# A change to a kernel

A Trainium2 kernel in raw Bass. Each change is traced through the code before it is run; then its result is given, and at the end why.

## The inputs

The reference program's inputs, by name, type and shape:

~~~text
x: float32 [16, 256, 512]
cond_2048: float32 [16, 512]
L0_cond_Wq: float32 [256, 256]
L0_cond_Wo: float32 [256, 256]
L2_cond_W_ih: float32 [512, 1536]
L2_cond_W_hh: float32 [512, 1536]
L2_cond_b_ih: float32 [1536]
L2_cond_b_hh: float32 [1536]
L3_cond_Wq: float32 [256, 256]
L3_cond_Wk: float32 [256, 256]
L3_cond_Wv: float32 [256, 256]
L3_cond_b: float32 [1]
~~~

## The kernel

This version passes the check below. Parts that the changes do not touch are left out, as marked.

~~~python
from contextlib import ExitStack
import math
import concourse.bass as bass
# ... lines 4 to 9 stand in the diff
P = 128
B, C, T = 16, 256, 512
CC, TC = C // P, T // P
TAPS = 16
PAD = TAPS - 1
GATES = 3
NEG = -1e20
H0, D0 = 8, 32
H3, D3 = 16, 16
QW = 32
# ... lines 20 to 26 stand in the diff
class Counts:
    def __init__(self, eng, s, pairs):
# ... lines 29 to 33 left out
def active(s, off):
    return not isinstance(s, int) or 0 <= s + off <= LAST
# ... lines 36 to 39 left out
        for par in range(2):
# ... lines 41 to 43 left out
class Ring:
    def __init__(self, tasks, taken, banks):
        self.tasks, self.taken, self.banks = tasks, taken, banks
    def bank(self, n):
        return self.banks[n % len(self.banks)]
    def bank_of(self, kind, idx=0):
        return self.bank(next(i for i, t in enumerate(self.tasks) if t[1] == kind and t[2] == idx))
    def at(self, slot):
        return [(n, t) for n, t in enumerate(self.tasks) if t[0] == slot]
    def free(self, eng, s, n):
        m = n - len(self.banks)
        while True:
# ... lines 56 to 60 left out
            if active(s, off):
                wait(eng, self.taken[kind], (s + off) * per + idx + 1)
                return
            m -= len(self.banks)
class Arena:
    def __init__(self, whole):
        self.whole, self.at = whole, 0
    def take(self, shape, dt):
# ... lines 69 to 75 stand in the diff
    n = TC * TC * GATES * P
    view = g.region[:, 0:4 * n].bitcast(F32).rearrange("p (w k j g f) -> p w k j g f", w=2, k=TC, j=TC, g=GATES)
# ... lines 78 to 81 left out
def setup_part(nc, g):
    with ExitStack() as ctx:
        sb = lambda name, shape, dt: ctx.enter_context(nc.sbuf_tensor(name, shape, dt))
# ... lines 85 to 93 stand in the diff
        bias_loaded, bias_ready, bias_stored = sem("setup_bias_loaded"), sem("setup_bias_ready"), sem("setup_bias_stored")
        zeroed = sem("ident_zeroed")
        ident_ready = sem("ident_ready")
        chain = sem("setup_chain")
        rows_ready = sem("rows_ready")
        condT_ready = sem("condT_ready")
        condT_taken = sem("condT_taken")
        rows_stored = sem("rows_stored")
        block = ctx.enter_context(nc.Block())
# ... lines 103 to 118 stand in the diff
            pool.memset(g.ident[:, :], 0.0).then_inc(zeroed, 1)
            pool.wait_ge(zeroed, 1)
            pool.affine_select(out=g.ident[:, :], in_=g.ident[:, :], compare_op=ALU.not_equal, fill=1.0,
                               base=0, pattern=[[-1, P]], channel_multiplier=1).then_inc(ident_ready, 1)
# ... lines 123 to 150 stand in the diff
            dve.wait_ge(bias_loaded, 32)
            link(dve.tensor_copy(bias_b[:, 0, :], bias_f[:, :]))
            link(dve.tensor_tensor(bias_f[:, :], bias_f[:, :], bias_b[:, 0, :], ALU.subtract))
            link(dve.tensor_copy(bias_b[:, 1, :], bias_f[:, :]))
            dve.tensor_tensor(bias_b[:, 2, :], bias_f[:, :], bias_b[:, 1, :], ALU.subtract).then_inc(bias_ready, 1)
def l0_part(nc, g):
    scale = 1.0 / math.sqrt(D0)
    SLOTS = 16
    AT = {"mtb": 1, "q1": 3, "v1": 5, "mta": 10, "q0": 11, "v0": 13, "out": 15, "reciprocal": 5, "sums": 10}
# ... lines 160 to 162 left out
    with ExitStack() as ctx:
        sb = lambda name, shape, dt: ctx.enter_context(nc.sbuf_tensor(name, shape, dt))
        sem = lambda name: ctx.enter_context(nc.semaphore("l0_" + name))
        probs = sb("l0_probs", [P, 4, 2, T], F32)
        xin = sb("l0_xin", [P, CC, T], F32)
        xres = sb("l0_xres", [P, CC, T], F32)
        mask_bc = sb("l0_mask_bc", [P, T], F32)
        qu = sb("l0_qu", [P, T], F32)
        kq = sb("l0_kq", [P, 2, CC, T], F32)
# ... lines 172 to 185 left out
        w_raw = xres
        pairs, o_ps, d_ps = g.exp_ps + [g.bank45], g.bank[6], g.bank[7]
        w_loaded, w_turned, w_taken = sem("w_loaded"), sem("w_turned"), sem("w_taken")
# ... lines 189 to 196 left out
        taken = {k: sem(k + "_taken") for k in kinds}
# ... lines 198 to 203 left out
        for slot in range(SLOTS):
# ... lines 205 to 209 left out
        tasks = Ring(order, taken, pairs)
# ... lines 211 to 283 left out
            def step(s, par):
                if active(s, 1):
                    set_masks(0, "mta", s + 1)
                    set_masks(1, "mtb", s + 1)
# ... lines 288 to 314 left out
            def evac_sums(s, par, grp):
                wait(act, o_done, SEGS * s + 4 * (grp + 1))
                wait(act, ready["out"], s - 1)
                act.activation(ctx_sb[:, par, grp, :], o_ps[:, :], ACT.Copy).then_inc(o_taken, 1)
# ... lines 319 to 413 left out
        def _(pe):
# ... lines 415 to 505 left out
            def step(s, par):
                for slot in range(SLOTS):
                    products(s, par, slot)
                    for n, (_, kind, idx, off, per) in tasks.at(slot):
                        if kind not in ("st", "max") and active(s, off):
                            tasks.free(pe, s, n)
                            task(s, par, n, kind)
                    seg = slot // 2 - 1
                    part = denominators if slot % 2 else weighted_sums
                    if seg >= 0 and active(s, 0):
                        part(s, par, seg)
                    if seg < 0 and active(s, -1):
                        part(s - 1, 1 - par, SEGS - 1)
            pipeline(pe, step, LAST + 1)
def gru_part(nc, g):
    G2 = 2 * P
    HALF = B
    SWAP = [(i + HALF) % QW for i in range(QW)]
    with ExitStack() as ctx:
        sb = lambda name, shape, dt: ctx.enter_context(nc.sbuf_tensor(name, shape, dt))
        sem = lambda name: ctx.enter_context(nc.semaphore("gru_" + name))
# ... lines 527 to 541 left out
        r_in, n_in, z_in = sem("r_ready"), sem("n_ready"), sem("z_ready")
# ... lines 543 to 553 stand in the diff
            sp.wait_ge(setup, 3)
            for j in range(TC):
                sp.dma_start(h_swap[QW * j:QW * j + HALF, :], g.cond[:, j * P:j * P + P]).then_inc(h0_loaded, 16)
# ... lines 557 to 563 left out
        def _(pool):
# ... lines 565 to 573 left out
            def add(t, p):
# ... lines 575 to 577 left out
                else:
                    count = pool.snap(pool.to_reg(t + 1))
# ... lines 580 to 583 left out
            def pair_steps(pair, par, more=True):
                if more:
                    stage(pair + 1, 1 - par)
                for p in range(2):
                    add(2 * pair + p, p)
            def chunk(n, last=False):
# ... lines 590 to 595 stand in the diff
            chunk(0)
            with pool.Fori(1, CHUNKS - 1) as n:
# ... lines 598 to 608 left out
        def _(pe):
# ... lines 610 to 629 left out
            def recur(t, p, par):
                wait(pe, hT_ready, t)
                rows = HALF if p == 0 else QW
# ... lines 633 to 643 left out
            def step(pair, par, more):
                for p in range(2):
                    t = 2 * pair + p
                    recur(t, p, par)
                    parts = [(pair + 1, 1 - par, (6 * p + i) // 4, ((6 * p + i) % 4,)) for i in range(6)] if more else []
                    for part in parts[0:4]:
                        feed(*part)
                    turn(t)
                    for part in parts[4:6]:
                        feed(*part)
# ... lines 654 to 657 left out
        def _(act):
            def step(pair, par, more):
                for p in range(2):
                    t = 2 * pair + p
                    wait(act, r_in, t + 1)
                    wait(act, m_done, t)
                    act.activation(r_sb[:, :], r_ps[par][:, 0:P], ACT.Sigmoid).then_inc(r_done, 1)
                    wait(act, a_done, t + 1)
                    wait(act, h_done, t)
                    act.activation(n_sb[:, :], a_ps[:, 0:P], ACT.Tanh).then_inc(n_done, 1)
                    wait(act, z_in, t + 1)
                    wait(act, e_done, t)
                    act.activation(z_sb[:, :], z_ps[par][:, 0:P], ACT.Sigmoid).then_inc(z_done, 1)
            loop(act, step)
        @block.vector
        def _(dve):
            dve.memset(ones[:, :], 1.0).then_inc(ones_ready, 1)
            dve.wait_ge(h0_loaded, 64)
            def conv_tap(n, m):
                k, tt = m // TC, m % TC
# ... lines 678 to 682 left out
                else:
                    wait(dve, conv_done, CONV * n + m - TC + 1)
# ... lines 685 to 691 stand in the diff
                    wait(dve, n_in, t + 1)
                    wait(dve, r_done, t + 1)
                    dve.tensor_tensor(m_sb[:, :], gates[:, P:2 * P], r_sb[:, :], ALU.mult).then_inc(m_done, 1)
                    wait(dve, m_done, t + 1)
                    wait(dve, n_done, t)
                    dve.tensor_tensor(a_ps[:, 0:P], gates[:, 0:P], m_sb[:, :], ALU.add).then_inc(a_done, 1)
                    wait(dve, n_done, t + 1)
                    wait(dve, swap_done, t)
                    dve.tensor_tensor(d_sb[:, :], h_swap[:, :], n_sb[:, :], ALU.subtract).then_inc(d_done, 1)
                    wait(dve, d_done, t + 1)
                    wait(dve, z_done, t + 1)
                    dve.tensor_tensor(e_sb[:, :], d_sb[:, :], z_sb[:, :], ALU.mult).then_inc(e_done, 1)
                    wait(dve, e_done, t + 1)
                    wait(dve, t_ready, t)
                    dve.tensor_tensor(h_sb[:, :], n_sb[:, :], e_sb[:, :], ALU.add).then_inc(h_done, 1)
                    wait(dve, h_done, t + 1)
                    wait(dve, t_ready, t + 1)
                    wait(dve, added, t - 1)
                    dve.tensor_copy(hT[:, 1 - p, :, (1 - p) * HALF:(1 - p) * HALF + HALF],
                                    t_ps[:, 0:P].rearrange("f (j q b) -> f j q b", q=2, b=B)[:, :, p, :]).then_inc(hT_ready, 1)
# ... lines 712 to 757 stand in the diff
        out_sb = sb("l3_out", [P, 2, T], F32)
        w_raw = l3_raw_weights(g)
        exp_ps, ring, o_ps = g.exp_ps, [g.bank[4], g.bank[5], g.bank[7]], g.bank[6]
        w_turned, w_taken, const_ready = sem("w_turned"), sem("w_taken"), sem("const_ready")
        v_const, o_const = sem("v_const"), sem("o_const")
        mask_loaded = sem("mask_loaded")
        stack_loaded = [sem("stack_lo_loaded"), sem("stack_hi_loaded")]
        q_stored, k_stored = sem("q_stored"), sem("k_stored")
        mrow_stored, mrow_loaded = sem("mrow_stored"), [sem("mrow_lo_loaded"), sem("mrow_hi_loaded")]
# ... lines 767 to 769 left out
        kinds = ("max", "xn", "q", "k", "v", "mta", "mtb")
# ... lines 771 to 779 stand in the diff
        xs_in = sem("xs_in")
        order = []
        for slot in range(SLOTS):
# ... lines 783 to 787 left out
        tasks = Ring(order, taken, ring)
        block = ctx.enter_context(nc.Block())
# ... lines 790 to 814 stand in the diff
            def store_parts(w, stored, made):
                wait(sp, part3_done, made)
# ... lines 817 to 824 left out
            def load_x3(s, grp, stored, count):
                wait(sp, x3_stored, stored)
                wait(sp, out_stored[grp % 2], count)
                rows = g.x3_dram[bass.ds(s, 1), GH * D3 * grp:GH * D3 * (grp + 1), :].rearrange("o r n -> (o r) n")
# ... lines 829 to 838 left out
            L = 16 * LOADS
            PAIRS = [(1, 0), (1, 2), (16, 0), (2, 2), (2, 3), (2, 4), (2, 5), (2, 6), (L, L), (L, 2 * L), (16, 16), (32, 32),
                     (32, 48), (32, 16), (4, 0), (4, 1), (4, 2), (4, 3), (4, -4), (4, -3), (4, -2), (4, -1), (64, 0),
                     (32, -32), (2, 7), (128, -128), (128, -64), (16 * STORES, 48 * STORES), (32, 0)]
            def step(s, par):
                n = Counts(sp, s, PAIRS)
                if active(s, 2):
# ... lines 846 to 852 stand in the diff
                    sp.dma_start(den_c[:, :], g.den_dram.rearrange("h (a n) -> (h a) n", n=DEN)).then_inc(den_read, 16)
# ... lines 854 to 878 left out
                if active(s, 2):
                    store_parts(0, k_stored, n(2, 6))
                    wait(sp, q_stored, n(16 * STORES, 48 * STORES))
                    wait(sp, k_stored, n(16 * STORES, 48 * STORES))
# ... lines 883 to 889 stand in the diff
                    store_out(s - 1, 2, n(4, -1))
                    store_out(s - 1, 3, n(4, 0))
                if active(s, 0):
                    store_den(2, n(4, 3))
# ... lines 894 to 904 stand in the diff
            def split_max(n, kind, need):
                wait(pool, mp1_done, n + 1)
                wait(pool, taken[kind], need)
                pool.tensor_tensor(max_parts[:, 1, :], neg_max[:, :], max_parts[:, 0, :], ALU.subtract).then_inc(mp_chain, 1)
                wait(pool, mp_chain, 2 * n + 1)
                pool.tensor_tensor(neg_max[:, :], neg_max[:, :], max_parts[:, 0, :], ALU.subtract).then_inc(mp_chain, 1)
                wait(pool, mp_chain, 2 * n + 2)
                pool.tensor_tensor(max_parts[:, 2, :], neg_max[:, :], max_parts[:, 1, :], ALU.subtract).then_inc(mp_done, 1)
            def finish(s, grp):
                wait(pool, rden_loaded[grp % 2], 16 * (2 * s + grp // 2 + 1))
                wait(pool, o_taken, 4 * s + grp + 1)
                pool.tensor_tensor(o_sb[:, grp, :], o_sb[:, grp, :], rden_bc[:, grp % 2, :], ALU.mult).then_inc(weighted, 1)
                wait(pool, weighted, 4 * s + grp + 1)
                wait(pool, x3_loaded[grp % 2], 32 * (2 * s + grp // 2 + 1))
# ... lines 919 to 928 stand in the diff
                if active(s, 2):
                    split(2 * (s + 2))
                if active(s, -1):
                    finish(s - 1, 0)
                    finish(s - 1, 1)
                if active(s, 2):
                    split(2 * (s + 2) + 1)
                if active(s, -1):
                    finish(s - 1, 2)
                if active(s, 1):
                    split_max(2 * (s + 1), "mta", s + 2)
                if active(s, -1):
                    finish(s - 1, 3)
            pipeline(pool, step, LAST + 1)
        @block.scalar
        def _(act):
            def evac_max(n, kind, need):
# ... lines 946 to 969 stand in the diff
                        act.activation(xs[:, :, :], g.xT[:, :, bass.ds(s + 2, 1), :].rearrange("p k o t -> p k (o t)"), ACT.Copy)\
                           .then_inc(xs_in, 1)
                    if slot - AT["xn"] in (0, 1) and active(s, 2):
                        idx = slot - AT["xn"]
                        wait(act, ready["xn"], 2 * (s + 2) + idx + 1)
                        wait(act, ready["v"], 2 * (s + 1))
                        wait(act, x3_stored, 16 * (s + 1))
# ... lines 977 to 1004 stand in the diff
                        idx = slot - AT["v"]
                        wait(act, ready["v"], 2 * (s + 1) + idx + 1)
                        wait(act, pv_done, SEGS * s)
# ... lines 1008 to 1013 stand in the diff
            dve.memset(o_ps[:, :], 0.0).then_inc(o_const, 1)
            for n in range(3):
                dve.wait_ge(w_turned, n + 1)
                if n < 2:
                    dve.tensor_copy(w_sb[:, n, :, :].rearrange("p c (r h) -> p c r h", h=H3),
                                    g.bank[n].rearrange("p (c h r) -> p c r h", c=CC, h=H3)).then_inc(w_taken, 1)
                else:
                    dve.tensor_copy(w_sb[:, n, :, :], g.bank[n].rearrange("p (c o) -> p c o", c=CC)).then_inc(w_taken, 1)
            def step(s, par):
                for slot in range(SLOTS):
                    for n, (_, kind, idx, off, per) in tasks.at(slot):
# ... lines 1025 to 1033 stand in the diff
                               .then_inc(taken["max"], 1)
                        if kind == "k":
# ... lines 1036 to 1049 stand in the diff
            pe.wait_ge(g.l3_w_loaded, 48)
            for n in range(3):
                for m in range(CC):
                    for c in range(CC):
# ... lines 1054 to 1059 stand in the diff
            def scores(s, par, slot):
                seg, hp = slot // 2, slot % 2
# ... lines 1062 to 1075 stand in the diff
                wait(pe, exp_done, SLOTS * s + 2 * seg + 2)
                if seg == 0:
                    wait(pe, taken["v"], 2 * (s + 1))
                if kt == 0:
                    wait(pe, o_taken, 4 * s + grp)
                for j in range(GH):
                    last = pe.matmul(o_ps[QW * j:QW * j + VW, :], v_sb[:, par, kt, GH * grp + j, :],
                                     probs[:, 2 * (seg % 2) + j // 2, j % 2, :], start=(kt == 0), stop=(kt == TC - 1))
                last.then_inc(pv_done, 1)
# ... lines 1085 to 1095 stand in the diff
                        last = pe.transpose(out[:, k * P:k * P + P], xs[:, k, idx * P:idx * P + P], g.ident[:, :])
                if kind in ("q", "k"):
                    wait(pe, taken["xn"], 2 * (s + 3))
# ... lines 1099 to 1101 left out
                if kind == "v":
                    for i in range(2):
                        kt = 2 * idx + i
# ... lines 1105 to 1107 left out
                if kind in ("mta", "mtb"):
                    half, b = (0, s + 1) if kind == "mta" else (1, s)
                    wait(pe, taken["max"], 64 * b + 32 * (half + 1))
                    for qt in range(TC):
                        last = pe.transpose(out[0:HH, qt * P:qt * P + P], maxes[:, half, qt, :], g.ident[:, :])
# ... lines 1113 to 1125 stand in the diff
                            weighted_sums(s, par, seg)
                        if seg < 0 and active(s, -1):
                            weighted_sums(s - 1, 1 - par, SEGS - 1)
            pipeline(pe, step, LAST + 1)
def build(nc, x, cond, l0_wq, l0_wo, l2_wi, l2_wh, l2_bi, l2_bh, l3_wq, l3_wk, l3_wv, l3_b, out):
    class G:
        pass
    g = G()
# ... lines 1134 to 1144 stand in the diff
        g.region = ctx.enter_context(nc.sbuf_tensor("region", [P, REGION], BF16))
        g.gru_w_loaded = ctx.enter_context(nc.semaphore("gru_w_loaded"))
# ... lines 1147 to 1152 stand in the diff
        g.bank = [g.exp_ps[i // 2][:, i % 2, :] for i in range(4)]
        g.bank45 = ctx.enter_context(nc.psum_tensor("bank45", [P, 2, T], F32))
        g.bank += [g.bank45[:, i, :] for i in range(2)]
        g.bank += [ctx.enter_context(nc.psum_tensor(f"bank{i}", [P, T], F32))[:, :] for i in range(6, 8)]
        setup_part(nc, g)
        l0_part(nc, g)
        g.xT = ctx.enter_context(nc.sbuf_tensor("xT", [P, TC, B, C], F32))
# ... lines 1160 to 1177 left out
~~~

## The check

Each version is built for the chip and then run in the instruction-level simulator with its race detector on. The run must end, and the outputs must be finite and agree with the reference within bounds. A version can fail by a data race, a semaphore race, a deadlock, NaN or inf, wrong values, a read of memory that it has not written, or a refusal by the build. The simulator fills memory that was never written with NaN and refuses most reads of bytes that still belong to an earlier tile. The race detector takes semaphore waits and drains, with what follows from them, as order. Queue order serves between TensorE's matmuls and transposes, except in the row-tile case below; on another engine it does not order a compute instruction's write after an earlier compute instruction's read, whatever the distance. It also counts as data races, when nothing orders them, two engines on one PSUM bank and 32-partition quadrant, reads included; two matmuls from different row tiles of one tiling mode into one bank and quadrant; and two Pool instructions in which different Q7 cores both read or both write the same 16 partitions, the cores being counted from each operand's start partition. A wait on an engine's compute instruction covers its earlier compute instructions. Most reads of SBUF or PSUM bytes last written under another tensor's name are refused, padding included.

## Change 1, to the kernel above

~~~diff
--- before.py
+++ after.py
@@ -4,6 +4,7 @@
 from concourse import mybir
 F32 = mybir.dt.float32
 BF16 = mybir.dt.bfloat16
+F16 = mybir.dt.float16
 ACT = mybir.ActivationFunctionType
 ALU = mybir.AluOpType
 AX_X = mybir.AxisListType.X
@@ -20,7 +21,8 @@
 GH = 4
 LAST = B - 1
 REGION = 2 * 4 * H0 * T
-assert REGION == 2 * 2 * H3 * T
+CW = 32
+CHUNKS = C // CW
 def wait(eng, sem, value):
     if not (isinstance(value, int) and value <= 0):
         eng.wait_ge(sem, value)
@@ -69,7 +71,7 @@
         n = math.prod(shape[1:]) * (2 if dt == F32 else 1)
         part = self.whole[0:shape[0], self.at:self.at + n]
         self.at += n
-        part = part.bitcast(F32) if dt == F32 else part
+        part = part.bitcast(dt) if dt != BF16 else part
         axes = "abcd"[:len(shape) - 1]
         return part.rearrange(f"p ({' '.join(axes)}) -> p {' '.join(axes)}", **dict(zip(axes, shape[1:])))
 def gru_weights(g):
@@ -85,9 +87,7 @@
         sem = lambda name: ctx.enter_context(nc.semaphore(name))
         cond_sb = sb("cond_sb", [B, T], F32)
         inv_sb = sb("inv_sb", [B, T], F32)
-        rows_sb = sb("rows_sb", [B, 6, T], BF16)
-        mb_sb = sb("mb_sb", [B, T], F32)
-        b_sb = sb("b_sb", [B, 1], F32)
+        rows_sb = sb("rows_sb", [B, T], BF16)
         bias_f = sb("bias_f", [2 * GATES, T], F32)
         bias_b = sb("bias_b", [2 * GATES, 3, T], BF16)
         loaded = sem("setup_loaded")
@@ -103,16 +103,14 @@
         @block.sync
         def _(sp):
             sp.dma_start(cond_sb[:, :], g.cond).then_inc(loaded, 16)
-            sp.dma_start(b_sb[:, :], g.l3_b.rearrange("(o n) -> o n", o=1).broadcast_to([B, 1])).then_inc(loaded, 16)
             for n, bias in enumerate((g.l2_bi, g.l2_bh)):
                 sp.dma_start(bias_f[GATES * n:GATES * n + GATES, :], bias.rearrange("(k n) -> k n", k=GATES))\
                   .then_inc(bias_loaded, 16)
             sp.wait_ge(rows_ready, 1)
-            for r in range(6):
-                sp.dma_start(g.rows[r], rows_sb[:, r, :]).then_inc(rows_stored, 16)
+            sp.dma_start(g.rows[0], rows_sb[:, :]).then_inc(rows_stored, 16)
             sp.wait_ge(bias_ready, 1)
             sp.dma_start(g.bias_dram, bias_b[:, :, :]).then_inc(bias_stored, 16)
-            sp.wait_ge(rows_stored, 16 * 6)
+            sp.wait_ge(rows_stored, 16)
             sp.wait_ge(bias_stored, 16)
         @block.gpsimd
         def _(pool):
@@ -123,28 +121,21 @@
         @block.tensor
         def _(pe):
             pe.wait_ge(ident_ready, 1)
-            pe.wait_ge(loaded, 32)
+            pe.wait_ge(loaded, 16)
             for k in range(TC):
                 last = pe.transpose(g.bank[0][:, k * TAPS:(k + 1) * TAPS], cond_sb[:, k * P:(k + 1) * P],
                                     g.ident[0:B, 0:B])
             last.then_inc(condT_ready, 1)
         @block.vector
         def _(dve):
-            dve.wait_ge(loaded, 32)
+            dve.wait_ge(loaded, 16)
             count = [0]
             def link(ins):
                 count[0] += 1
                 ins.then_inc(chain, 1)
                 dve.wait_ge(chain, count[0])
             link(dve.tensor_scalar(inv_sb[:, :], cond_sb[:, :], -1.0, 1.0, ALU.mult, ALU.add))
-            link(dve.tensor_scalar(rows_sb[:, 0, :], inv_sb[:, :], NEG * math.sqrt(D0), None, ALU.mult))
-            link(dve.tensor_copy(rows_sb[:, 1, :], cond_sb[:, :]))
-            link(dve.tensor_scalar(rows_sb[:, 2, :], inv_sb[:, :], NEG, None, ALU.mult))
-            link(dve.tensor_scalar(mb_sb[:, :], cond_sb[:, :], b_sb[:, 0:1], None, ALU.mult))
-            link(dve.tensor_copy(rows_sb[:, 3, :], mb_sb[:, :]))
-            link(dve.tensor_tensor(mb_sb[:, :], mb_sb[:, :], rows_sb[:, 3, :], ALU.subtract))
-            link(dve.tensor_copy(rows_sb[:, 4, :], mb_sb[:, :]))
-            link(dve.tensor_tensor(rows_sb[:, 5, :], mb_sb[:, :], rows_sb[:, 4, :], ALU.subtract))
+            link(dve.tensor_scalar(rows_sb[:, :], inv_sb[:, :], NEG * math.sqrt(D0), None, ALU.mult))
             dve.wait_ge(condT_ready, 1)
             dve.tensor_copy(g.condT[:, :, :].rearrange("p k b -> p (k b)"), g.bank[0][:, 0:TC * TAPS])\
                .then_inc(rows_ready, 1)
@@ -543,11 +534,10 @@
         r_done, z_done, n_done = sem("r_done"), sem("z_done"), sem("n_done")
         m_done, a_done, d_done, e_done, h_done = (sem(k + "_done") for k in ("m", "a", "d", "e", "h"))
         swap_done, t_ready, hT_ready, added = sem("swap_done"), sem("t_ready"), sem("hT_ready"), sem("added")
-        conv_done = sem("conv_done")
+        conv_done, max_done = sem("conv_done"), sem("max_done")
         block = ctx.enter_context(nc.Block())
         N = C
-        CW = 32
-        CHUNKS, PAIRS = C // CW, CW // 2
+        PAIRS = CW // 2
         CONV = TAPS * TC
         @block.sync
         def _(sp):
@@ -590,6 +580,8 @@
                 for q in range(PAIRS):
                     if q == PAIRS - 1 and not last:
                         pool.wait_ge(conv_done, CONV * (n + 2))
+                    if q == 0:
+                        pool.wait_ge(max_done, TC * (n + 1))
                     pair_steps(PAIRS * n + q, q % 2, not (last and q == PAIRS - 1))
             pool.wait_ge(conv_done, CONV)
             stage(0, 0)
@@ -685,7 +677,12 @@
                     more = acc
                 dve.scalar_tensor_tensor(out=acc, in0=src, scalar=g.condT[:, tt, tap:tap + 1], in1=more,
                                          op0=ALU.mult, op1=ALU.add).then_inc(conv_done, 1)
-            def step(pair, par, taps):
+            def greatest(n, tt):
+                wait(dve, conv_done, CONV * (n + 1))
+                dve.tensor_reduce(g.xmax[:, bass.ds(n, 1), tt:tt + 1].rearrange("p a b -> p (a b)"),
+                                  g.xT[:, tt, :, bass.ds(CW * n, CW)], mybir.AxisListType.XY, ALU.max, apply_absolute_value=True)\
+                   .then_inc(max_done, 1)
+            def step(pair, par, taps, after=()):
                 gates = n_ps[par]
                 for p in range(2):
                     t = 2 * pair + p
@@ -712,46 +709,61 @@
                     dve.stream_shuffle(h_swap[:, :], h_sb[:, :], SWAP).then_inc(swap_done, 1)
                     for n, m in taps[p]:
                         conv_tap(n, m)
+                    for n, tt in after[p] if after else ():
+                        greatest(n, tt)
             BUSY = CW - 2
             share = [range(CONV * i // BUSY, CONV * (i + 1) // BUSY) for i in range(BUSY)] + [(), ()]
             def chunk(n, last=False):
                 for q in range(PAIRS):
-                    step(PAIRS * n + q, q % 2, [[] if last else [(n + 1, m) for m in share[2 * q + p]] for p in range(2)])
+                    step(PAIRS * n + q, q % 2, [[] if last else [(n + 1, m) for m in share[2 * q + p]] for p in range(2)],
+                         [[(n + 1, 2 * p), (n + 1, 2 * p + 1)] for p in range(2)] if q == PAIRS - 1 and not last else ())
             for m in range(CONV):
                 conv_tap(0, m)
+            for tt in range(TC):
+                greatest(0, tt)
             chunk(0)
             with dve.Fori(1, CHUNKS - 1) as n:
                 chunk(n)
             chunk(CHUNKS - 1, last=True)
 def l3_part(nc, g):
-    AUG = 6 * D3
+    AUG = 3 * D3
     KMAX, KALL = AUG + 4, AUG + 7
+    HALF = P // 2
+    TOP, UNIT, LOW = 2.0 ** 9, 2.0 ** 11, 65504.0
     SLOTS = 32
     SEGS = 16
     GROUPS, HH = H3 // GH, H3 // 2
-    LOADS = 4
-    AT = {"xn": 1, "mtb": 1, "q": 3, "q part1": 4, "q part2": 7, "k": 9, "k part1": 13, "k part2": 17, "mta": 16, "v": 18,
+    LOADS = 6
+    AT = {"xn": 1, "mtb": 1, "q": 3, "q part1": 4, "k": 9, "k part1": 13, "mta": 16, "v": 18,
           "reciprocal": 5}
     VW = D3 + 1
     DEN = H3 * T // P
-    PLACES = (((0, 1, 2), (3, 4), (5,)), ((0, 3, 5), (1, 4), (2,)))
-    STORES = 6
+    PLACES = (((0, 2), (1,)), ((0, 1), (2,)))
+    STORES = 3
     with ExitStack() as ctx:
         sb = lambda name, shape, dt: ctx.enter_context(nc.sbuf_tensor(name, shape, dt))
         sem = lambda name: ctx.enter_context(nc.semaphore("l3_" + name))
-        stack = g.region[:, :].rearrange("p (a w h t) -> p a w h t", a=2, w=2, h=H3)
-        arena = Arena(g.early)
-        probs = arena.take([P, 4, 2, T], F32)
+        stack = g.region[:, 0:REGION // 2].bitcast(F16).rearrange("p (a w h t) -> p a w h t", a=2, w=2, h=HH)
+        arena, spare = Arena(g.early), Arena(g.region[:, REGION // 2:4 * TC * TC * GATES * P])
+        probs = spare.take([P, 4, 2, T], F32)
         xs = arena.take([P, TC, C], F32)
         xn = arena.take([P, 2, CC, T], F32)
         mask_bc = arena.take([P, T], F32)
         kq = arena.take([P, CC, T], F32)
-        parts = arena.take([P, 3, CC, T], BF16)
+        parts = arena.take([P, 2, CC, T], F16)
         v_sb = arena.take([P, 2, TC, H3, VW], F32)
         w_sb = arena.take([P, 3, CC, C], F32)
         maxes = arena.take([P, 2, TC, HH], F32)
         neg_max = sb("l3_neg_max", [HH, T], F32)
-        max_parts = arena.take([HH, 3, T], BF16)
+        max_parts = arena.take([HH, 3, T], F16)
+        cols = arena.take([P, 8], F32)
+        tops = arena.take([8, 8], F32)
+        bound = arena.take([1, 8], F32)
+        factors = arena.take([P, 4], F32)
+        cond_sb = arena.take([B, T], F32)
+        b_sb = arena.take([B, 2], F32)
+        rows_sb = arena.take([B, 4, T], F16)
+        one_row = arena.take([1, P], F32)
         o_sb = arena.take([P, GROUPS, T], F32)
         den_c = arena.take([P, DEN], F32)
         rden_bc = sb("l3_rden", [P, 2, T], F32)
@@ -771,9 +783,12 @@
         ready = {k: sem(k + "_ready") for k in kinds}
         taken = {k: sem(k + "_taken") for k in kinds}
         st_ready, exp_done, pv_done = sem("st_ready"), sem("exp_done"), sem("pv_done")
-        part1_done, res1_done, part2_done, part3_done = (
-            sem("part1_done"), sem("res1_done"), sem("part2_done"), sem("part3_done"))
+        part1_done, part3_done = sem("part1_done"), sem("part3_done")
         mp1_done, mp_chain, mp_done = sem("mp1_done"), sem("mp_chain"), sem("mp_done")
+        chain, cols_ready, turned, tops_ready, tops_turned = (
+            sem("chain"), sem("cols_ready"), sem("turned"), sem("tops_ready"), sem("tops_turned"))
+        bound_ready, spread_ready, factors_ready = sem("bound_ready"), sem("spread_ready"), sem("factors_ready")
+        cond_loaded, rows_ready, rows_stored = sem("cond_loaded"), sem("rows_ready"), sem("rows_stored")
         o_taken, recip_done = sem("o_taken"), sem("recip_done")
         weighted, scaled = sem("weighted"), sem("scaled")
         x3_stored, x3_loaded = sem("x3_stored"), [sem("x3_loaded0"), sem("x3_loaded1")]
@@ -790,25 +805,26 @@
         @block.sync
         def _(sp):
             def load_stack(s, par, half, before):
-                hs = slice(HH * half, HH * half + HH)
+                hs = slice(HH // 2 * half, HH // 2 * half + HH // 2)
                 if isinstance(s, int) and s == 0 and half == 0:
                     sp.wait_ge(const_ready, 2)
                 wait(sp, stack_loaded[half], before)
-                for w in range(2):
-                    sp.dma_start(stack[0:AUG, par, w, hs, :],
-                                 g.kq_dram[w].rearrange("t (r h) n -> (t r) h n", h=H3)[:, hs, :]).then_inc(stack_loaded[half], 16)
-                sp.dma_start(stack[AUG:AUG + 1, par, 0, hs, :],
-                             g.rows[2, bass.ds(s, 1), :].rearrange("a (o n) -> a o n", o=1).broadcast_to([1, HH, T]))\
-                  .then_inc(stack_loaded[half], 16)
-                sp.dma_start(stack[AUG + 1:KMAX, par, 0, hs, :],
-                             g.rows[3:6, bass.ds(s, 1), :].broadcast_to([3, HH, T])).then_inc(stack_loaded[half], 16)
+                for hf in range(2):
+                    for w in range(2):
+                        sp.dma_start(stack[HALF * hf:HALF * hf + AUG, par, w, hs, :],
+                                     g.kq_dram[w].rearrange("t (r h f) n -> f (t r) h n", h=HH, f=2)[hf][:, hs, :])\
+                          .then_inc(stack_loaded[half], 16)
+                    sp.dma_start(stack[HALF * hf + AUG:HALF * hf + KMAX, par, 0, hs, :],
+                                 g.rows3[0:4, bass.ds(s, 1), :].broadcast_to([4, HH // 2, T])).then_inc(stack_loaded[half], 16)
             def store_max_rows(par, half, made, read, stored):
                 wait(sp, mp_done, made)
                 wait(sp, mrow_loaded[half], read)
                 sp.dma_start(g.mrow_dram[half].rearrange("p h n -> h p n"), max_parts[:, :, :]).then_inc(mrow_stored, 16)
                 wait(sp, mrow_stored, stored)
-                sp.dma_start(stack[KMAX:KALL, par, 1, HH * half:HH * half + HH, :], g.mrow_dram[half])\
-                  .then_inc(mrow_loaded[half], 16)
+                for hf in range(2):
+                    sp.dma_start(stack[HALF * hf + KMAX:HALF * hf + KALL, par, 1, HH // 2 * half:HH // 2 * half + HH // 2, :],
+                                 g.mrow_dram[half].rearrange("p (h f) n -> f p h n", f=2)[hf])\
+                      .then_inc(mrow_loaded[half], 16)
             def store_den(grp, count):
                 wait(sp, o_taken, count)
                 sp.dma_start(g.den_dram[GH * grp:GH * grp + GH, :], o_sb[D3:P:QW, grp, :]).then_inc(den_stored, 16)
@@ -846,7 +862,7 @@
                     wait(sp, taken["k"], n(2, 4))
                     sp.dma_start(mask_bc[:, :], g.cond[bass.ds(s + 2, 1), :].broadcast_to([P, T])).then_inc(mask_loaded, 16)
                 if active(s, 0):
-                    store_max_rows(par, 1, n(2, 2), n(16, 0), n(32, 32))
+                    store_max_rows(par, 1, n(2, 2), n(32, 0), n(32, 32))
                 if active(s, -1):
                     store_den(3, n(4, 0))
                     wait(sp, den_stored, n(64, 0))
@@ -883,7 +899,7 @@
                     wait(sp, st_ready, n(32, 16))
                     load_stack(s + 2, par, 0, n(L, 2 * L))
                 if active(s, 1):
-                    store_max_rows(1 - par, 0, n(2, 3), n(16, 16), n(32, 48))
+                    store_max_rows(1 - par, 0, n(2, 3), n(32, 32), n(32, 48))
                 if active(s, 0):
                     store_den(1, n(4, 2))
                 if active(s, -1):
@@ -894,11 +910,19 @@
                 if active(s, 2):
                     wait(sp, st_ready, n(32, 32))
                     load_stack(s + 2, par, 1, n(L, 2 * L))
+            sp.dma_start(cond_sb[:, :], g.cond).then_inc(cond_loaded, 16)
+            sp.dma_start(b_sb[:, 0:1], g.l3_b.rearrange("(o n) -> o n", o=1).broadcast_to([B, 1])).then_inc(cond_loaded, 16)
+            sp.wait_ge(rows_ready, 1)
+            sp.dma_start(g.rows3.rearrange("r b n -> b r n"), rows_sb[:, :, :]).then_inc(rows_stored, 16)
+            sp.wait_ge(rows_stored, 16)
             pipeline(sp, step, LAST + 1)
             for done in out_stored:
                 sp.wait_ge(done, 16 * GH * 2 * B)
         @block.gpsimd
         def _(pool):
+            for hf in range(2):
+                pool.memset(stack[HALF * hf + QW:HALF * hf + HALF, :, :, :, :], UNIT).then_inc(const_ready, 1)
+                pool.wait_ge(const_ready, hf + 1)
             pool.memset(v_sb[:, :, :, :, D3:VW], 1.0).then_inc(v_const, 1)
             pool.wait_ge(v_const, 1)
             pool.memset(out_sb[QW * (GH - 1):P, :, :], 0.0).then_inc(v_const, 1)
@@ -919,10 +943,7 @@
                 pool.tensor_tensor(out_sb[:, grp % 2, :], out_sb[:, grp % 2, :], o_sb[:, grp, :], ALU.add).then_inc(scaled, 1)
             def split(n):
                 wait(pool, part1_done, n + 1)
-                pool.tensor_tensor(kq[:, :, :], kq[:, :, :], parts[:, 0, :, :], ALU.subtract).then_inc(res1_done, 1)
-                wait(pool, res1_done, n + 1)
-                wait(pool, part2_done, n + 1)
-                pool.tensor_tensor(parts[:, 2, :, :], kq[:, :, :], parts[:, 1, :, :], ALU.subtract).then_inc(part3_done, 1)
+                pool.tensor_tensor(parts[:, 1, :, :], kq[:, :, :], parts[:, 0, :, :], ALU.subtract).then_inc(part3_done, 1)
             def step(s, par):
                 if active(s, 0):
                     split_max(2 * s + 1, "mtb", s + 1)
@@ -946,24 +967,25 @@
                 wait(act, ready[kind], need)
                 wait(act, mp_done, n)
                 wait(act, mrow_stored, 16 * n)
-                act.activation(neg_max[:, :], tasks.bank_of(kind)[0:HH, :], ACT.Copy, scale=-1.0).then_inc(mp1_done, 1)
-                act.activation(max_parts[:, 0, :], tasks.bank_of(kind)[0:HH, :], ACT.Copy, scale=-1.0).then_inc(taken[kind], 1)
+                act.activation(neg_max[:, :], tasks.bank_of(kind)[0:HH, :], ACT.Copy, scale=-1.0 / UNIT).then_inc(mp1_done, 1)
+                act.activation(max_parts[:, 0, :], tasks.bank_of(kind)[0:HH, :], ACT.Copy, scale=-1.0 / UNIT).then_inc(taken[kind], 1)
             def evac_sums(s, grp):
                 wait(act, pv_done, SEGS * s + 4 * (grp + 1))
                 wait(act, scaled, 4 * (s - 1) + grp + 1)
                 act.activation(o_sb[:, grp, :], o_ps[:, :], ACT.Copy).then_inc(o_taken, 1)
             def part1(n):
                 act.activation(parts[:, 0, :, :], kq[:, :, :], ACT.Copy).then_inc(part1_done, 1)
-            def part2(n):
-                wait(act, res1_done, n + 1)
-                act.activation(parts[:, 1, :, :], kq[:, :, :], ACT.Copy).then_inc(part2_done, 1)
             def step(s, par):
                 for slot in range(SLOTS):
                     seg, hp = slot // 2, slot % 2
+                    if slot == 2 and active(s, -1):
+                        evac_sums(s - 1, 3)
+                    if slot in (10, 18, 26) and active(s, 0):
+                        evac_sums(s, (slot - 10) // 8)
                     if active(s, 0):
                         wait(act, st_ready, SLOTS * s + slot + 1)
                         wait(act, pv_done, SEGS * s + seg - 1)
-                        act.activation(probs[:, 2 * (seg % 2) + hp, :, :], exp_ps[slot % 2][:, :, :], ACT.Exp)\
+                        act.activation(probs[:, 2 * (seg % 2) + hp, :, :], exp_ps[slot % 2][:, :, :], ACT.Exp, scale=factors[:, 2:3])\
                            .then_inc(exp_done, 1)
                     if slot == 0 and active(s, 2):
                         wait(act, ready["xn"], 2 * (s + 2))
@@ -977,28 +999,20 @@
                         act.activation(xn[:, par, idx, :], tasks.bank_of("xn", idx)[:, :], ACT.Copy).then_inc(taken["xn"], 1)
                     if slot == AT["mtb"] and active(s, 0):
                         evac_max(2 * s + 1, "mtb", s + 1)
-                    if slot == 2 and active(s, -1):
-                        evac_sums(s - 1, 3)
                     if slot - AT["q"] in (0, 1) and active(s, 2):
                         idx = slot - AT["q"]
                         wait(act, ready["q"], 2 * (s + 2) + idx + 1)
                         wait(act, part3_done, 2 * (s + 2))
-                        act.activation(kq[:, idx, :], tasks.bank_of("q", idx)[:, :], ACT.Copy, scale=1.0 / math.sqrt(D3))\
+                        act.activation(kq[:, idx, :], tasks.bank_of("q", idx)[:, :], ACT.Copy, scale=factors[:, 1:2])\
                            .then_inc(taken["q"], 1)
                     if slot == AT["q part1"] and active(s, 2):
                         wait(act, taken["q"], 2 * (s + 3))
                         wait(act, k_stored, 16 * STORES * (s + 2))
                         part1(2 * (s + 2))
-                    if slot == AT["q part2"] and active(s, 2):
-                        part2(2 * (s + 2))
-                    if slot in (10, 18, 26) and active(s, 0):
-                        evac_sums(s, (slot - 10) // 8)
                     if slot == AT["k part1"] and active(s, 2):
                         wait(act, taken["k"], 2 * (s + 3))
                         wait(act, q_stored, 16 * STORES * (s + 3))
                         part1(2 * (s + 2) + 1)
-                    if slot == AT["k part2"] and active(s, 2):
-                        part2(2 * (s + 2) + 1)
                     if slot == AT["mta"] and active(s, 1):
                         evac_max(2 * (s + 1), "mta", s + 2)
                     if slot - AT["v"] in (0, 1) and active(s, 1):
@@ -1008,6 +1022,7 @@
                         act.activation(v_sb[:, 1 - par, 2 * idx:2 * idx + 2, :, 0:D3].rearrange("p k h d -> p (k h) d"),
                                        tasks.bank_of("v", idx)[:, :].rearrange("p (n d) -> p n d", d=D3), ACT.Copy)\
                            .then_inc(taken["v"], 1)
+            act.wait_ge(factors_ready, 1)
             pipeline(act, step, LAST + 1)
         @block.vector
         def _(dve):
@@ -1025,9 +1040,9 @@
                         if not active(s, off):
                             continue
                         if kind == "max":
-                            head, qt = idx // TC, idx % TC
+                            head, qt = 2 * (idx // 2 // TC) + idx % 2, idx // 2 % TC
                             half = head // HH
-                            if head % HH == 0 and qt == 0:
+                            if idx % 32 == 0:
                                 wait(dve, ready["mta" if half == 0 else "mtb"], s + 1)
                             wait(dve, ready["max"], 64 * (s + 1) + idx + 1)
                             dve.tensor_reduce(maxes[:, half, qt, head % HH:head % HH + 1], tasks.bank(n)[:, :], AX_X, ALU.max)\
@@ -1036,14 +1051,48 @@
                             wait(dve, ready["k"], 2 * (s + 2) + idx + 1)
                             wait(dve, mask_loaded, 16 * (s + 3))
                             wait(dve, part3_done, 2 * (s + 2) + 1)
-                            dve.tensor_tensor(kq[:, idx, :], tasks.bank(n)[:, :], mask_bc[:, :], ALU.mult)\
-                               .then_inc(taken["k"], 1)
+                            dve.scalar_tensor_tensor(out=kq[:, idx, :], in0=tasks.bank(n)[:, :], scalar=factors[:, 0:1], in1=mask_bc[:, :],
+                                                     op0=ALU.mult, op1=ALU.mult).then_inc(taken["k"], 1)
                     if slot == AT["reciprocal"] and active(s, -1):
                         wait(dve, den_read, 16 * s)
                         dve.reciprocal(den_c[:, :], den_c[:, :]).then_inc(recip_done, 1)
-            dve.wait_ge(w_turned, 3)
+            dve.wait_ge(g.l3_w_loaded, 48)
+            dve.memset(cols[:, :], 0.0).then_inc(chain, 1)
+            dve.wait_ge(chain, 1)
+            dve.tensor_reduce(cols[:, 0:1], g.xmax[:, :, :], mybir.AxisListType.XY, ALU.max).then_inc(cols_ready, 1)
             for w in range(2):
-                dve.memset(stack[AUG:KALL, :, w, :, :], 1.0).then_inc(const_ready, 1)
+                dve.tensor_reduce(cols[:, 1 + 2 * w:3 + 2 * w], w_raw[:, w, :, :], AX_X, ALU.add, apply_absolute_value=True)\
+                   .then_inc(cols_ready, 1)
+            dve.wait_ge(turned, 1)
+            dve.tensor_reduce(tops[:, 0:1], g.bank[3][0:8, 0:P], AX_X, ALU.max).then_inc(tops_ready, 1)
+            dve.wait_ge(tops_turned, 1)
+            dve.wait_ge(cond_loaded, 32)
+            count = [1]
+            def link(ins):
+                count[0] += 1
+                ins.then_inc(chain, 1)
+                dve.wait_ge(chain, count[0])
+            link(dve.tensor_copy(bound[:, 0:5], g.bank[3][0:1, P:P + 5]))
+            link(dve.tensor_reduce(bound[:, 5:6], bound[:, 1:5], AX_X, ALU.max))
+            link(dve.scalar_tensor_tensor(out=bound[:, 6:7], in0=bound[:, 0:1], scalar=1.0, in1=bound[:, 5:6], op0=ALU.add, op1=ALU.mult))
+            link(dve.scalar_tensor_tensor(out=bound[:, 7:8], in0=b_sb[0:1, 0:1], scalar=-1.0, in1=b_sb[0:1, 0:1], op0=ALU.mult, op1=ALU.max))
+            link(dve.scalar_tensor_tensor(out=bound[:, 6:7], in0=bound[:, 7:8], scalar=1.0, in1=bound[:, 6:7], op0=ALU.max, op1=ALU.max))
+            link(dve.reciprocal(bound[:, 7:8], bound[:, 6:7]))
+            link(dve.tensor_scalar(bound[:, 0:1], bound[:, 7:8], TOP, None, ALU.mult))
+            link(dve.tensor_scalar(bound[:, 1:2], bound[:, 7:8], TOP / math.sqrt(D3), None, ALU.mult))
+            link(dve.scalar_tensor_tensor(out=bound[:, 2:3], in0=bound[:, 6:7], scalar=TOP ** -2, in1=bound[:, 6:7], op0=ALU.mult, op1=ALU.mult))
+            link(dve.scalar_tensor_tensor(out=bound[:, 3:4], in0=bound[:, 7:8], scalar=TOP ** 2 / UNIT, in1=bound[:, 7:8],
+                                          op0=ALU.mult, op1=ALU.mult))
+            dve.memset(one_row[:, :], 1.0).then_inc(bound_ready, 1)
+            dve.wait_ge(spread_ready, 1)
+            dve.tensor_copy(factors[:, :], g.bank[3][:, 2 * P:2 * P + 4]).then_inc(factors_ready, 1)
+            dve.wait_ge(factors_ready, 1)
+            link(dve.tensor_scalar(rows_sb[:, 0, :], cond_sb[:, :], LOW, -LOW, ALU.mult, ALU.add))
+            link(dve.tensor_scalar(cond_sb[:, :], cond_sb[:, :], b_sb[:, 0:1], factors[0:B, 3:4], ALU.mult, ALU.mult))
+            link(dve.tensor_copy(rows_sb[:, 1, :], cond_sb[:, :]))
+            link(dve.tensor_tensor(cond_sb[:, :], cond_sb[:, :], rows_sb[:, 1, :], ALU.subtract))
+            link(dve.tensor_copy(rows_sb[:, 2, :], cond_sb[:, :]))
+            dve.tensor_tensor(rows_sb[:, 3, :], cond_sb[:, :], rows_sb[:, 2, :], ALU.subtract).then_inc(rows_ready, 1)
             pipeline(dve, step, LAST + 1)
         @block.tensor
         def _(pe):
@@ -1054,6 +1103,13 @@
                         last = pe.transpose(g.bank[n][:, c * C + m * P:c * C + m * P + P],
                                             w_raw[:, n, m, c * P:c * P + P], g.ident[:, :])
                 last.then_inc(w_turned, 1)
+            pe.wait_ge(cols_ready, 3)
+            pe.transpose(g.bank[3][0:8, 0:P], cols[:, :], g.ident[:, :]).then_inc(turned, 1)
+            pe.wait_ge(tops_ready, 1)
+            pe.transpose(g.bank[3][0:1, P:P + 8], tops[:, 0:1], g.ident[0:8, 0:8]).then_inc(tops_turned, 1)
+            pe.wait_ge(bound_ready, 1)
+            pe.matmul(g.bank[3][:, 2 * P:2 * P + 4], one_row[:, :], bound[:, 0:4], start=True, stop=True).then_inc(spread_ready, 1)
+            pe.wait_ge(factors_ready, 1)
             pe.wait_ge(w_taken, 3)
             pe.wait_ge(v_const, 2)
             pe.wait_ge(o_const, 1)
@@ -1062,14 +1118,12 @@
                 grp, kt = seg // 4, seg % 4
                 if slot % 16 == 0:
                     wait(pe, stack_loaded[slot // 16], 16 * LOADS * (s + 1))
-                    wait(pe, mrow_loaded[slot // 16], 16 * (s + 1))
+                    wait(pe, mrow_loaded[slot // 16], 32 * (s + 1))
                 wait(pe, exp_done, SLOTS * s + slot - 1)
-                for hh in range(2):
-                    h = GH * grp + 2 * hp + hh
-                    last = pe.matmul(exp_ps[slot % 2][:, hh, :], stack[0:KALL, par, 0, h, kt * P:kt * P + P],
-                                     stack[0:KALL, par, 1, h, :], start=True, stop=True)
-                    if hh == 0:
-                        yield
+                for hf in range(2):
+                    rows = slice(HALF * hf, HALF * hf + KALL)
+                    last = pe.matmul(exp_ps[slot % 2][:, hf, :], stack[rows, par, 0, 2 * grp + hp, kt * P:kt * P + P],
+                                     stack[rows, par, 1, 2 * grp + hp, :], start=True, stop=True)
                 last.then_inc(st_ready, 1)
             def weighted_sums(s, par, seg):
                 grp, kt = seg // 4, seg % 4
@@ -1085,11 +1139,12 @@
             def task(s, par, n, kind, idx):
                 out = tasks.bank(n)
                 if kind == "max":
-                    head, qt = idx // TC, idx % TC
+                    h, qt, hf = idx // 2 // TC, idx // 2 % TC, idx % 2
                     if idx % 32 == 0:
-                        wait(pe, stack_loaded[head // HH], 16 * LOADS * (s + 2))
-                    last = pe.matmul(out, stack[0:KMAX, 1 - par, 1, head, qt * P:qt * P + P],
-                                     stack[0:KMAX, 1 - par, 0, head, :], start=True, stop=True)
+                        wait(pe, stack_loaded[2 * h // HH], 16 * LOADS * (s + 2))
+                    rows = slice(HALF * hf, HALF * hf + KMAX)
+                    last = pe.matmul(out, stack[rows, 1 - par, 1, h, qt * P:qt * P + P],
+                                     stack[rows, 1 - par, 0, h, :], start=True, stop=True)
                 if kind == "xn":
                     wait(pe, xs_in, s + 3)
                     for k in range(TC):
@@ -1113,13 +1168,12 @@
                 last.then_inc(ready[kind], 1)
             def step(s, par):
                 for slot in range(SLOTS):
-                    heads = scores(s, par, slot) if active(s, 0) else iter(())
-                    next(heads, None)
+                    if active(s, 0):
+                        scores(s, par, slot)
                     for n, (_, kind, idx, off, per) in tasks.at(slot):
                         if active(s, off):
                             tasks.free(pe, s, n)
                             task(s, par, n, kind, idx)
-                        next(heads, None)
                     if slot % 2:
                         seg = slot // 2 - 1
                         if seg >= 0 and active(s, 0):
@@ -1134,11 +1188,12 @@
     g.x, g.cond, g.l0_wq, g.l0_wo, g.l2_wi, g.l2_wh, g.l2_bi, g.l2_bh = x, cond, l0_wq, l0_wo, l2_wi, l2_wh, l2_bi, l2_bh
     g.l3_wq, g.l3_wk, g.l3_wv, g.l3_b, g.out = l3_wq, l3_wk, l3_wv, l3_b, out
     dram = lambda name, shape, dt: nc.dram_tensor(name, shape, dt, kind="Internal").ap()
-    g.rows = dram("mask_rows", (6, B, T), BF16)
+    g.rows = dram("mask_rows", (1, B, T), BF16)
+    g.rows3 = dram("mask_bias_rows", (4, B, T), F16)
     g.bias_dram = dram("bias_parts", (2 * GATES, 3, T), BF16)
-    g.kq_dram = dram("key_query_scratch", (2, 6, C, T), BF16)
+    g.kq_dram = dram("key_query_scratch", (2, 3, C, T), F16)
     g.x3_dram = dram("x3_scratch", (B, C, T), F32)
-    g.mrow_dram = dram("max_scratch", (2, 3, H3 // 2, T), BF16)
+    g.mrow_dram = dram("max_scratch", (2, 3, H3 // 2, T), F16)
     g.den_dram = dram("den_scratch", (H3, T), F32)
     g.rden_dram = dram("rden_scratch", (H3, T), F32)
     with ExitStack() as ctx:
@@ -1147,6 +1202,7 @@
         g.l3_w_loaded = ctx.enter_context(nc.semaphore("l3_w_loaded"))
         g.ident = ctx.enter_context(nc.sbuf_tensor("ident", [P, P], F32))
         g.condT = ctx.enter_context(nc.sbuf_tensor("condT", [P, TC, B], F32))
+        g.xmax = ctx.enter_context(nc.sbuf_tensor("xmax", [P, CHUNKS, TC], F32))
         g.early = ctx.enter_context(nc.sbuf_tensor("x1", [P, 2 * TC * B * (PAD + C)], BF16))
         g.x1 = g.early[:, :].bitcast(F32).rearrange("p (k b c) -> p k b c", k=TC, b=B)
         g.exp_ps = [ctx.enter_context(nc.psum_tensor(f"exp_ps{i}", [P, 2, T], F32)) for i in range(2)]
~~~

### Trace

1. The diff, in order.
- F16, global `CW`, `CHUNKS`; `Arena.take` bitcasts to `dt`.
- Setup: `rows_sb` becomes [B, T]; `g.rows` keeps one row; `loaded` 32→16, `rows_stored` 96→16.
- GRU: `max_done`, `greatest` writes `g.xmax`, and Pool waits on it.
- L3 layout: `AUG` 48, `KMAX` 52, `KALL` 55; the heads split over partitions 0 and 64; `stack` F16 in half of `region`; `probs` in the other part; small arena tiles.
- L3 semaphores: `part2_done`, `res1_done` go; a setup chain of 11 is added.
- SP: `load_stack`, `store_max_rows`, row setup. Pool: UNIT memsets, shorter `split`. ACT: scales, `evac_sums` earlier, part 2 removed.
- DVE: head numbering, bound chain. PE: two-row-tile `scores`/`max`, bank 3 setup. DRAM shapes; `xmax` tile.

2. Setup. DVE and PE wait `loaded` 16 for the one cond DMA. The mask-row op is linked on `chain`; `rows_ready` follows it, so SP stores a finished row. Any user of old row 1 is in lines left out.

3. GRU maxima: can Pool add h before the maximum is read? `greatest` waits `conv_done` CONV*(n+1), then increments `max_done`. Chunk 0 gives 4 before `chunk(0)`. At the last pair of chunk n, p=0 does (n+1, 0), (n+1, 1) and p=1 does 2 and 3, giving 4*(n+2). Pool at q=0 of chunk n waits `TC * (n + 1)`: 4, 8, ..., 32. The last chunk is 7, and its 32 arrives in chunk 6. Its taps were issued earlier, since `share` leaves the last two steps empty. DVE waits only for `added` t-1, which chunk n's Pool work supplies, so there is no cycle. The size-1 merge in "p a b -> p (a b)" resembles `load_x3`'s "(o r) n" on a one-element slice. Closed.

4. Space. The arena has 2*4*16*271 = 34688 two-byte units. Takes: 2048+4096+1024+2048+2048+4352+3072+128+1536 = 20352; small tiles 56; `cond_sb` 1024, `b_sb` 4, `rows_sb` 2048, `one_row` 256; `o_sb` 4096, `den_c` 128: 27964. It fits. `stack` is 2*2*8*512 = 16384 units; `spare` is 16384 to 24576, exactly `probs`' 8192. The GRU weights end at 24576. Where `w_raw` lies is left out; `spare`'s end suggests the part above. The new memset starts before `w_turned`, and touches only units 0 to 16383.

5. Constant rows: who writes rows KMAX..KALL of w=0 and AUG..KMAX of w=1? Pool memsets 32:64 and 96:128 of all `stack` to UNIT, waiting after each. SP waits `const_ready` 2 before the first load, so the loads of rows 32..47 and the mask rows land after it. Pool's next memset of `v_sb` follows a wait, which closes different Q7 cores writing one partition group.

6. Loads. `load_stack` has 2 halves times (2+1) = 6 DMAs = `LOADS`, L=96. PE waits 96*(s+1) and SP waits 96s+192 for s+2. Source "f (t r) h n": t stride 131072 is 16 times r's 8192, so it merges; head is 2h+f. `hs` is 4 of 8. `PLACES` gives parts (0,1,0) against (0,0,1), hence hi·hi, lo·hi, hi·lo; 3 stores, `STORES` 3.

7. Max rows. Each store now makes two loads, 32 per half per step. Half 1 uses n(32, 0) and `mrow_stored` 32s+32; half 0 of s+1 uses 32s+32 and 32s+48; all are in `PAIRS`. PE waits 32*(s+1). The DRAM rewrite waits the earlier loads. Destination [3, 4, T] matches "f p h n". Overwriting row 52..54 follows SP's wait on `st_ready` for s-2. Closed.

8. Row tiles: do two row tiles meet in one bank? `scores` writes bank `hf` of the pair, so each bank keeps one tile. `max` alternates hf over a ring of three; n and n+3 share a bank with opposite tiles, but `tasks.free` waits for DVE's `taken`, itself after `ready`. 55 rows at partition 64 stay within 64. PE's idx→(h, qt, hf) matches DVE's `2 * (idx // 2 // TC) + idx % 2`; idx 31 is head 7, idx 32 is head 8, so the halves agree.

9. Setup chain: deadlock or unwritten read? DVE finishes `w_taken`, memsets `cols`, makes 3 `cols_ready`; PE transposes to bank 3, `turned`; DVE writes `tops[:, 0:1]`; PE transposes only that column; DVE waits `cond_loaded` 32, which SP issues before anything else. `chain` starts at 1 and `count` at 1. `bound` columns 0..3 are written before `bound_ready`, which also orders DVE's read of bank 3 before PE's write. PE, ACT and DVE wait `factors_ready` before use. SP waits `rows_ready`, the chain's end. No cycle. `b_sb` column 1 is never read.

10. ACT order: can `evac_sums` before the exp stall? At slot 10 it needs `pv_done` 16s+4, PE's seg 3 in slot 9, needing `exp_done` 32s+8 and scores through slot 9, needing exps up to slot 7. All precede. Slots 18, 26 and 2 need segs 7, 11 and 15, likewise. `scaled` comes from `finish(s - 1, grp)`, and SP issues the loads that it needs ahead of its `st_ready` 32s+16 wait. Exact task slots are left out.

11. `split`: parts[1] is written after `part1_done`; ACT's `part1` had waited `q_stored` or `k_stored`, so the old reads are over. `kq` is no longer modified; its next write waits `part3_done`. The removed waits guarded only the removed residual.

12. Values. M bounds (max|x|+1)*max row sum of |w|, with |h| at most 1. k is at most 512, q at most 128. A masked key gets -65504*2048, which after M²/2^18 is about -512·M², so exp gives 0; a fully masked row has max/UNIT = -65504, which F16 holds. Two F16 parts keep about 22 bits. Scales cancel: (512/M)(512/M)·M²/2^18 = 1, and bias 2^18/(2048·M²)·2048 likewise. An [P,1] scale is an operand that the Trainium skill's ScalarE page describes.

13. Weighing. No step ends in a fault. The riskiest access is the alternating row tiles in the three-bank ring, closed by `tasks.free(pe, s, n)`. Remaining doubt is the operand form of Copy with a pointer scale and the unseen users of `g.rows`. The forecast is that it passes.

Verdict before the run: it passes the check (chance of passing: 77 in 100).

### Result

The version passed the check. It also gave the right result on a Trainium2 chip.

## Why change 1 passed

A near version failed with a data race:

~~~text
RaceCondition: Serialization hazard (Pool instruction with Q7 core 0 writing SBUF partitions 32-47 then Pool instruction with Q7 core 2 writing SBUF partitions 32-47): the earlier instruction is Pool instruction #430 and engine Pool is only synchronized with Pool instructions through #429 when the current instruction issues; two Q7 cores both reading, or both writing, the same 16 SBUF partitions at the same time can corrupt data and hang the Pool engine (seen on trn2 hardware). Make the Pool engine wait for the earlier instruction's completion before it issues the current one.
Earlier instruction:
[cut]
~~~

From that version to this one:

~~~diff
--- before.py
+++ after.py
@@ -923,4 +923,5 @@
             for hf in range(2):
                 pool.memset(stack[HALF * hf + QW:HALF * hf + HALF, :, :, :, :], UNIT).then_inc(const_ready, 1)
+                pool.wait_ge(const_ready, hf + 1)
             pool.memset(v_sb[:, :, :, :, D3:VW], 1.0).then_inc(v_const, 1)
             pool.wait_ge(v_const, 1)
~~~

The easiest break is the new Pool setup before `pool.memset(v_sb[:, :, :, :, D3:VW], 1.0)`. The task's checker rule and the message decide it. Two Pool instructions in which different Q7 cores write the same 16 partitions need a completion wait or an explicit drain between them, even when the bytes differ. Cores are counted from each operand's start partition.

The memset of `stack[HALF * hf + QW:HALF * hf + HALF, :, :, :, :]` at `hf` 0 starts at partition 32, so its core 0 writes 32-47. The `v_sb` memset starts at 0, so its core 2 writes 32-47. At `hf` 1 core 0 writes 96-111, which core 6 writes in the `v_sb` memset. The two UNIT memsets, 32-63 and 96-127, do not meet.

`pool.wait_ge(const_ready, hf + 1)` reaches 1, then 2, before the `v_sb` memset issues. The near version lacks only that line. Its message, core 0 then core 2 on 32-47 with Pool synchronized only through #429, fits #430 as the `hf` 0 memset and the later one as `v_sb`'s; likely, since the message prints no source lines. The Trainium skill's GPSIMD page agrees that consecutive Pool instructions are no barrier between cores.

The trace in hindsight. Step 5 decided it: "Pool's next memset of `v_sb` follows a wait" names the line the near version lacks, though without the core numbers. Step 13 ranked the alternating row tiles as riskiest; the near run broke at step 5's place instead.

Recounted and right: the arena sum 27964 of 34688 over the printed takes, 96 per stack load, 32 per max row load, `max_done` 4 to 32, `pv_done` 16s+4 from seg 3 in slot 9.

Step 8's opposite tiles at n and n+3 and step 10's task slots rested on left-out lines. The pass settles step 13's two doubts: the pointer scale on Copy is accepted, and no user of a dropped `g.rows` row breaks.

To carry over. When a change adds a Pool memset that starts at a nonzero partition, count the Q7 cores from each operand's start and check for a completion wait or an explicit drain before the next Pool write to the same 16 partitions, even into another tensor.
